# A change to a kernel

A Trainium2 kernel in raw Bass. Each change is traced through the code before it is run; then its result is given, and at the end why.

## The inputs

From the reference program:

~~~python
kernel_name = 'mk_seq_postln_d1_jaxref_r4_3b8f8a'
~~~

The reference program's inputs, by name, type and shape:

~~~text
L0_attn_hidden_states: float32 [8, 512, 512]
L0_attn_in_proj_w: float32 [2048, 512]
L0_attn_conv_w: float32 [1024, 4]
L0_attn_conv_b: float32 [1024]
L0_attn_x_proj_w: float32 [64, 1024]
L0_attn_dt_proj_w: float32 [1024, 32]
L0_attn_dt_proj_b: float32 [1024]
L0_attn_A_log: float32 [1024, 16]
L0_attn_D: float32 [1024]
L0_attn_out_proj_w: float32 [512, 1024]
L0_ffn_gate_w: float32 [8, 512]
L0_ffn_expert_w: float32 [8, 512, 512]
L0_ffn_expert_b: float32 [8, 512]
~~~

## The kernel

This version passes the check below. Parts that the changes do not touch are left out, as marked.

~~~python
from contextlib import ExitStack
import concourse.bass as bass
from concourse import mybir
ALU = mybir.AluOpType
ACT = mybir.ActivationFunctionType
F32 = mybir.dt.float32
U32 = mybir.dt.uint32
I32 = mybir.dt.int32
AX = mybir.AxisListType
P = 128
NB = 8
L = 512
DM = 512
DI = 2 * DM
NS = 16
RANK = DM // 16
TAPS = 4
NE = 8
TOP = 2
KD = DM // P
ND = DI // P
NT = L // P
KX = RANK + 2 * NS
HALF = DI // DM
EPS = 1e-5
# ... lines 26 to 83 stand in the diff
def block_of(piece):
    name = piece[0]
    if name == "z":
        return ("Wz", piece[1]), piece[2] == NT - 1
    if name == "out":
        return ("Wo", piece[1]), piece[2] == NT - 1
# ... lines 90 to 102 stand in the diff
        return k % 2, self.bank_base + k // 2 + 1
    def weights(self, block):
        s, k = self.seg.place[block]
        return s, self.w_base[s] + (k + 1)
# ... lines 107 to 122 stand in the diff
            return ctx.enter_context(nc.sbuf_tensor(name, shape, dt))
        def sem(name):
            return ctx.enter_context(nc.semaphore(name))
# ... lines 126 to 133 stand in the diff
        ones = sb("ones", [P, P])
        ramp = sb("ramp", [P, 2 * NE + NT])
        cw = sb("cw", [P, ND, TAPS])
        cb = sb("cb", [P, ND])
        dtb = sb("dtb", [P, ND])
        dskip = sb("dskip", [P, ND])
# ... lines 140 to 152 stand in the diff
        Ct = [sb(f"Ct{s}", [P, NT, NS]) for s in range(2)]
        y = [sb(f"y{s}", [P, NT, DI]) for s in range(2)]
        zs = [sb(f"zs{s}", [P, DM]) for s in range(2)]
        tokT = sb("tokT", [P, KD, L])
        res = sb("res", [P, NT, DM])
# ... lines 158 to 166 left out
        hits = sb("hits", [P, NT, NE])
        gap = sb("gap", [P, NT])
        eg = sb("eg", [P, NT])
        den = sb("den", [P, NT])
# ... lines 171 to 177 stand in the diff
        begin = sb("begin", [P, NE])
        row = sb("row", [P, NT, NE])
        hit_row = sb("hit_row", [P, NT, TOP, NE])
        place = sb("place", [P, NT, TOP], U32)
# ... lines 182 to 188 stand in the diff
        b_dram = nc.dram_tensor("b_scratch", (NB, NS, L), F32).ap()
        xs_dram = nc.dram_tensor("sorted_tokens", (TILES * P, DM), F32).ap()
        ys_dram = nc.dram_tensor("sorted_results", (TILES * P, DM), F32).ap()
        const_in = sem("const_in")
# ... lines 193 to 204 stand in the diff
        b_loaded = pair("b_loaded")
        sp_step = sem("sp_step")
        sp_ready = sem("sp_ready")
        delta_ready = sem("delta_ready")
        u_ready = sem("u_ready")
        exp_done = sem("exp_done")
        dbu_done = sem("dbu_done")
# ... lines 212 to 217 stand in the diff
        lnv_ready = sem("lnv_ready")
        rstd_ready = sem("rstd_ready")
        x1_ready = sem("x1_ready")
        route_step = sem("route_step")
        gap_ready = sem("gap_ready")
        eg_ready = sem("eg_ready")
        wt_ready = sem("wt_ready")
        hits_ready = sem("hits_ready")
        place_ready = sem("place_ready")
        owner_ready = sem("owner_ready")
# ... lines 228 to 234 stand in the diff
        out_stored = sem("out_stored")
        seen, seen_sp, seen_pool = sem("seen"), sem("seen_sp"), sem("seen_pool")
        def tok(t):
            return slice(t * P, (t + 1) * P)
        def block_src(block):
# ... lines 240 to 245 left out
            elif kind == "Wo":
                src = w_outT[cols, :]
            else:
                src = w_expT[h]
            return src.rearrange("(k p) n -> p k n", p=P)
        NCONST = 12
# ... lines 252 to 262 stand in the diff
                             (dskip[:, :], D.rearrange("(k p) -> p k", p=P)),
                             (negA[:, :, :], A_log.rearrange("(k p) n -> p k n", p=P))):
                with nc.allow_non_contiguous_dma(reason="small constants"):
                    sync.dma_start(dst, src).then_inc(const_in, 16)
            for s in range(2):
# ... lines 268 to 278 stand in the diff
                s = w.weights(("We", k))[0]
                sync.dma_start(wslot[s][:, :, :], block_src(("We", e))).then_inc(w_loaded[s], 16)
            def load_tokens(k):
                s = k % 2
                sync.dma_start(zs[s][:, :], xs_dram[k * P:(k + 1) * P, :]).then_inc(xs_in[s], 16)
# ... lines 284 to 295 stand in the diff
                elif name == "xproj":
                    s, v = w.bank(x)
                    sync.wait_ge(bank_taken[s], v)
                    sync.dma_start(b_dram[w.p], xdbl[RANK:RANK + NS, :]).then_inc(b_stored, 16)
# ... lines 300 to 324 left out
                elif used_up:
                    s, v = w.bank(x)
                    for after in w.seg.after[block]:
                        if after[0] != "We":
                            sync.wait_ge(bank_full[s], v)
                            slot = w.seg.place[block][0]
                            sync.dma_start(wslot[slot][:, :, :], block_src(after)).then_inc(w_loaded[slot], 16)
                        elif after[1] >= 2:
                            sync.wait_ge(bank_full[s], v)
                            load_expert(w, after[1])
# ... lines 335 to 355 stand in the diff
            def accumulate(dst, lhs, rhs, n):
                for k in range(n):
                    mm = nc.tensor.matmul(dst, lhs(k), rhs(k), start=(k == 0), stop=(k == n - 1))
                return mm
            def states(G, n, t, first):
                s = t % 2
                if t == 0:
                    pe.wait_ge(scan_done, G * ND + ND)
                if not (first and n == 0 and t < 2):
                    pe.wait_ge(acc_done, G * NT + (t - 1))
                for j in range(ND):
                    mm = nc.tensor.transpose(hTp[s][:, j * P:(j + 1) * P], hst[n % 2][:, j, tok(t)], ident[:, :])
                mm.then_inc(hT_done, 1)
            def piece(w, x):
# ... lines 370 to 374 left out
                if not (isinstance(v, int) and v == 1):
                    pe.wait_ge(bank_taken[s], v - 1)
                block, used_up = block_of(x)
                if block:
                    slot_w, loads = w.weights(block)
# ... lines 380 to 392 stand in the diff
                    for t in range(NT):
                        mm = nc.tensor.matmul(ps[:, t * NS:(t + 1) * NS], xdbl[0:KX, tok(t)], ident[0:KX, RANK + NS:KX], start=True, stop=True)
                elif name == "yinit":
                    j = x[1]
                    pe.wait_ge(xd_ready, w.p * ND + (j + 1))
                    for t in range(NT):
# ... lines 399 to 410 stand in the diff
                    for k in range(KD):
                        mm = nc.tensor.transpose(ps[:, tok(k)], zs[t % 2][:, tok(k)], ident[:, :])
                elif name == "out":
                    h, t = x[1], x[2]
                    sy, vy = w.bank(("yT", h, t))
                    pe.wait_ge(bank_taken[sy], vy)
# ... lines 417 to 428 left out
                elif name == "wT":
                    pe.wait_ge(wt_ready, w.e + 1)
                    for t in range(NT):
                        mm = nc.tensor.matmul(ps[0:NE, tok(t)], wt[:, t, :], ident[:, :], start=True, stop=True)
                elif name == "bias":
# ... lines 434 to 440 stand in the diff
                        mm = nc.tensor.matmul(ps[:, 0:NE], ones[:, :], hits[:, t, :], start=(t == 0), stop=(t == NT - 1))
                elif name == "rank":
                    for t in range(NT):
                        for i in range(t + 1):
                            mm = nc.tensor.matmul(ps[:, t * NE:(t + 1) * NE], (before if i == t else ones)[:, :], hits[:, i, :],
                                                  start=(i == 0), stop=(i == t))
                elif name == "xsT":
# ... lines 448 to 450 left out
                    for i in range(KD):
                        mm = nc.tensor.transpose(ps[:, tok(i)], zs[slot][:, tok(i)], ident[:, :])
                elif name == "moe":
                    k = x[1]
                    sx, vx = w.bank(("xsT", k))
                    pe.wait_ge(bank_taken[sx], vx)
# ... lines 457 to 527 stand in the diff
                        act.wait_ge(yg_done, w.e * (HALF * NT) + HALF * NT)
                    nc.scalar.activation(y[1 - w.odd][:, :, j * P:(j + 1) * P], ps[:, :].rearrange("p (t d) -> p t d", t=NT),
                                         ACT.Copy).then_inc(bank_taken[s], 1)
                    if j + 2 < ND:
                        skip_term(w, j + 2)
                elif name == "dt":
                    j, a = x[1], side[x[1] % 2]
# ... lines 535 to 552 stand in the diff
                elif name == "ln1":
                    rsqrt(w, 0)
                elif name == "ln2":
                    rsqrt(w, 1)
                elif name == "gate":
# ... lines 558 to 641 stand in the diff
            def norm(w, base, t):
                dve.wait_ge(rstd_ready, w.e * 2 + (base + 1))
                return nc.vector.tensor_scalar(res[:, t, :], res[:, t, :], mv[:, t, 0:1], rstd[:, t:t + 1], ALU.subtract, ALU.mult)
            def stats(w, base, t):
                nc.vector.bn_stats(st[:, t, :], res[:, t, :]).then_inc(st_done, 1)
# ... lines 647 to 651 left out
            def piece(w, x):
                name = x[0]
                if name in ("Ct", "out", "gate", "bias"):
                    s, v = w.bank(x)
                    ps = bank[s]
                    dve.wait_ge(bank_full[s], v)
                if name == "x":
                    j = x[1]
                    s, v = w.bank(x)
                    dve.wait_ge(bank_taken[s], v)
# ... lines 662 to 678 stand in the diff
                        dve.wait_ge(res_in, w.e * 16 + 16)
                    if h:
                        so, vo = w.bank(("out", 0, t))
                        dve.wait_ge(bank_taken[so], vo)
                    nc.vector.tensor_tensor(res[:, t, :], ps[:, :], res[:, t, :], ALU.add).then_inc(bank_taken[s], 1)
# ... lines 684 to 756 left out
                elif name == "combine":
# ... lines 758 to 761 left out
                    for c in range(TOP):
                        if c:
                            dve.wait_ge(combined, w.e * (TOP * NT) + (TOP * t + c + 1))
                        nc.vector.scalar_tensor_tensor(res[:, t, :], choices(t)[c], mix[:, t, c:c + 1], res[:, t, :],
                                                       ALU.mult, ALU.add).then_inc(combined, 1)
                    dve.wait_ge(combined, w.e * (TOP * NT) + (TOP * (t + 1) + 1))
                    stats(w, 1, t)
                elif name == "ln2":
                    aggregate(w, 1)
                elif name == "ln2x":
# ... lines 772 to 781 stand in the diff
                            dve.wait_ge(dbu_done, w.b * (NS * ND) + tile)
# ... lines 783 to 801 stand in the diff
    import concourse.bacc as bacc
    from concourse.bass_utils import run_bass_kernel_spmd
    def arr(name):
# ... lines 805 to 832 left out
~~~

## The check

Each version is built for the chip and then run in the instruction-level simulator with its race detector on. The run must end, and the outputs must be finite and agree with the reference within bounds. A version can fail by a data race, a semaphore race, a deadlock, NaN or inf, wrong values, a read of memory that it has not written, or a refusal by the build. The simulator fills memory that was never written with NaN and refuses most reads of bytes that still belong to an earlier tile.

## Change 1, to the kernel above

~~~diff
--- before.py
+++ after.py
@@ -26,58 +26,59 @@
 TILES = (TOP * L + NE * (P - 1)) // P
 FORI = 3
 USES_BANK = ("z", "yT", "out", "x1T", "gate", "count", "rank", "wT", "bias", "xsT", "moe", "x", "xproj", "Ct", "yinit", "dt")
-def half_pieces(h):
-    z, yt, out = ([(name, h, t) for t in range(NT)] for name in ("z", "yT", "out"))
-    return [z[0], z[1], yt[0], z[2], yt[1], z[3], out[0], yt[2], out[1], yt[3], out[2], out[3]]
-def each(name, n):
-    return [(name, j) for j in range(n)]
-X, YINIT, DT = each("x", ND), each("yinit", ND), each("dt", ND)
-X1T, BIAS, GATHER, COMBINE = each("x1T", NT), each("bias", NT), each("gather", NT), each("combine", NT)
-XST, MOE = each("xsT", TILES), each("moe", TILES)
-EPI_HEAD = [("load_res",)] + half_pieces(0) + half_pieces(1)
-EXPERTS = [XST[0]] + sum([[XST[k + 1], MOE[k]] for k in range(TILES - 1)], []) + [MOE[TILES - 1]]
-SORT = [("count",), ("rank",), ("place",), ("scatter",)]
-END = COMBINE + [("ln2",), ("ln2x",), ("store",)]
-PRO = [("load_hidT",)] + X + [("xsilu",), ("xproj",), ("Ct",)] + YINIT
-EPI = EPI_HEAD + [("ln1",), ("ln1x",)] + X1T + [("gate",)] + SORT + [("load_E",), ("route",), ("wT",)] \
-    + EXPERTS[:6] + BIAS + EXPERTS[6:] + GATHER
-FULL = EPI_HEAD + [("load_hidT",), ("ln1",)] + X[0:2] + [("ln1x",), X[2]] + X1T + [X[3], ("gate",), X[4]] + SORT \
-    + [X[5], ("route",), X[6], ("wT",), X[7], ("load_E",), ("xsilu",)] + BIAS + EXPERTS[:8] + [("xproj",)] + EXPERTS[8:14] \
-    + [("Ct",)] + EXPERTS[14:] + YINIT[:4] + GATHER + YINIT[4:]
-STEPS = NS * NT
-COST = {"z": 34, "x": 34, "out": 34, "moe": 34, "yT": 5, "x1T": 5, "xsT": 5, "yinit": 7, "xproj": 69, "bias": 9, "gather": 5}
-def spread(pieces, with_pro, with_epi):
-    first, last = 2, STEPS - NT
-    total = sum(COST.get(x[0], 3) for x in pieces)
-    steps, done = [[] for _ in range(STEPS)], 0
-    for x in pieces:
-        steps[first + done * (last - first) // total].append(x)
-        done += COST.get(x[0], 3)
-    for q in range(NT):
-        if with_pro:
-            steps[last + q] += DT[2 * q:2 * q + 2]
-        if with_epi:
-            steps[last + q] += END[2 * q:2 * q + 2]
-    return steps
+QUARTERS = ND // 2
+STEPS = NS * QUARTERS
+PRO = [(15, ("load_hx",)), (29, ("load_hz",)), (33, ("xproj",)), (36, ("Ct",))]
+EPI = [(0, ("load_res",)), (19, ("ln1",)), (20, ("ln1x",)), (25, ("gate",)), (27, ("count",)), (27, ("rank",)), (27, ("place",)),
+       (28, ("route",)), (30, ("wT",)), (31, ("load_E",)), (62, ("ln2",)), (63, ("ln2x",)), (63, ("store",))]
+for j in range(ND):
+    at = 17 + 8 * j // 5
+    PRO += [(at + 3, ("sig", j)), (at, ("x", j)), (36 + j, ("yinit", j)), (44 + 8 * j // 5, ("dt", j))]
+for h in range(HALF):
+    for t in range(NT):
+        at = 2 * (h * NT + t)
+        EPI += [(at, ("z", h, t)), (at + 3, ("yT", h, t)), (at + 5, ("out", h, t))]
+for t in range(NT):
+    EPI += [(22 + t // 2, ("x1T", t)), (28 + t // 2, ("scatter", t)), (46 + 3 * t, ("bias", t)), (59 + t // 2, ("gather", t)),
+            (61 + t // 2, ("combine", t))]
+for k in range(TILES):
+    at = 35 + 3 * k // 2
+    EPI += [(at - 2, ("xsT", k)), (at, ("moe", k))]
+RANK_OF = {name: r for r, name in enumerate(("sig", "yT", "xsT", "x1T", "Ct", "yinit", "count", "rank"))}
+def in_order(pieces):
+    return sorted(pieces, key=lambda x: (x[0], RANK_OF.get(x[1][0], len(RANK_OF))))
+LAG = {
+    "act": {"sig": 0, "xproj": 2, "ln1": 2, "gate": 2, "ln2": 1},
+    "dve": {"x": 2, "z": 2, "combine": 0, "ln2": 0, "ln2x": 0},
+    "pool": {"gather": 0, "dt": 2},
+}
+DEFAULT_LAG = {"pe": 0, "sp": 0, "act": 1, "dve": 1, "pool": 1}
 class Segment:
-    def __init__(self, steps, blocks, next_blocks):
+    def __init__(self, pieces, blocks, next_blocks, steps=STEPS):
+        self.pieces = in_order(pieces)
         self.steps = steps
-        flat = [x for s in steps for x in s]
-        self.use = {x: k for k, x in enumerate(x for x in flat if x[0] in USES_BANK)}
+        self.use = {x: k for k, x in enumerate(x for _, x in self.pieces if x[0] in USES_BANK)}
         self.blocks = blocks
         self.place = {x: (s, k) for s in range(2) for k, x in enumerate(blocks[s])}
         self.after = {x: (blocks[s] + next_blocks[s:s + 1])[k + 1:k + 2] for x, (s, k) in self.place.items()}
+    def parts(self, engine):
+        if not self.steps:
+            return [[x for _, x in self.pieces]]
+        steps = [[] for _ in range(self.steps)]
+        for at, x in self.pieces:
+            steps[min(self.steps - 1, at + LAG.get(engine, {}).get(x[0], DEFAULT_LAG[engine]))].append(x)
+        return steps
 def slots(*parts):
     return [sum([p[s] for p in parts], []) for s in range(2)]
 W_ZO = [[("Wz", 0), ("Wz", 1)], [("Wo", 0), ("Wo", 1)]]
 W_X = [[("Wx", 0)], [("Wx", 1)]]
 W_E = [[("We", k) for k in range(1, TILES, 2)], [("We", k) for k in range(0, TILES, 2)]]
 FIRST_X, FIRST_ZO = [("Wx", 0), ("Wx", 1)], [("Wz", 0), ("Wo", 0)]
-SEG_FIRST = Segment([PRO + DT], W_X, FIRST_X)
-SEG_PRO = Segment(spread(PRO, True, False), W_X, FIRST_ZO)
-SEG_FULL = Segment(spread(FULL, True, True), slots(W_ZO, W_X, W_E), FIRST_ZO)
-SEG_EPI = Segment(spread(EPI, False, True), slots(W_ZO, W_E), FIRST_ZO)
-SEG_LAST = Segment([EPI + END], slots(W_ZO, W_E), [])
+SEG_FIRST = Segment([x for x in PRO if x[1] != ("load_hz",)], W_X, FIRST_X, 0)
+SEG_PRO = Segment(PRO, W_X, FIRST_ZO)
+SEG_FULL = Segment(PRO + EPI, slots(W_ZO, W_X, W_E), FIRST_ZO)
+SEG_EPI = Segment(EPI + [(15, ("load_hz",))], slots(W_ZO, W_E), FIRST_ZO)
+SEG_LAST = Segment(EPI, slots(W_ZO, W_E), [], 0)
 PRO_USES, EPI_USES = len(SEG_PRO.use) // 2, len(SEG_EPI.use) // 2
 PRO_W, EPI_W = [len(x) for x in SEG_PRO.blocks], [len(x) for x in SEG_EPI.blocks]
 assert len(SEG_FULL.use) == 2 * (PRO_USES + EPI_USES)
@@ -90,13 +91,13 @@
     if name == "moe":
         return ("We", piece[1]), True
     if name == "x":
-        return ("Wx", piece[1] // 4), piece[1] % 4 == 3
+        return ("Wx", piece[1] // KD), piece[1] % KD == KD - 1
     return None, False
-LAST_READER = {block_of(x)[0]: x for x in PRO + EPI if block_of(x)[1]}
+LAST_READER = {block_of(x)[0]: x for _, x in in_order(PRO + EPI) if block_of(x)[1]}
 class When:
-    def __init__(self, seg, b, odd, e_half, p_half, bank_base, w_base):
+    def __init__(self, seg, b, odd, bank_base, w_base):
         self.seg, self.b, self.odd = seg, b, odd
-        self.e, self.p, self.e_half, self.p_half = b - 1, b + 1, e_half, p_half
+        self.e, self.p = b - 1, b + 1
         self.bank_base, self.w_base = bank_base, w_base
     def bank(self, piece):
         k = self.seg.use[piece]
@@ -107,16 +108,16 @@
 def periods(engine, period, last):
     def w_base(pros, epis):
         return [pros * PRO_W[s] + epis * EPI_W[s] for s in range(2)]
-    period(When(SEG_FIRST, -1, 1, 0, 0, 0, w_base(0, 0)))
-    period(When(SEG_PRO, 0, 0, 0, 0, PRO_USES, w_base(1, 0)))
+    period(When(SEG_FIRST, -1, 1, 0, w_base(0, 0)))
+    period(When(SEG_PRO, 0, 0, PRO_USES, w_base(1, 0)))
     per = PRO_USES + EPI_USES
     with engine.Fori(0, FORI) as i:
         for u in range(2):
-            period(When(SEG_FULL, i * 2 + (1 + u), 1 - u, i, i + 1, i * (2 * per) + (2 * PRO_USES + u * per),
+            period(When(SEG_FULL, i * 2 + (1 + u), 1 - u, i * (2 * per) + (2 * PRO_USES + u * per),
                         [i * (2 * (PRO_W[s] + EPI_W[s])) + (2 * PRO_W[s] + u * (PRO_W[s] + EPI_W[s])) for s in range(2)]))
     done = 2 * FORI
-    period(When(SEG_EPI, NB - 1, 1, (NB - 2) // 2, 0, 2 * PRO_USES + done * per, w_base(NB, done)))
-    last(When(SEG_LAST, NB, 0, (NB - 1) // 2, 0, 2 * PRO_USES + done * per + EPI_USES, w_base(NB, done + 1)))
+    period(When(SEG_EPI, NB - 1, 1, 2 * PRO_USES + done * per, w_base(NB, done)))
+    last(When(SEG_LAST, NB, 0, 2 * PRO_USES + done * per + EPI_USES, w_base(NB, done + 1)))
 def build(nc, hid, hidT, w_inT, conv_w, conv_b, w_xT, w_dtT, dt_b, A_log, D, w_outT, gateT, w_expT, exp_b, ident_c, before_c, ramp_c, out):
     with ExitStack() as ctx:
         def sb(name, shape, dt=F32):
@@ -126,8 +127,8 @@
         def pair(name):
             return [sem(f"{name}{s}") for s in range(2)]
         w_x = sb("w_x", [P, ND, KX])
-        w_dt = sb("w_dt", [RANK, DI])
-        expb = sb("expb", [NE, DM])
+        w_rows = sb("w_rows", [KX + NE, DI])
+        w_dt, expb = w_rows[0:RANK, :], w_rows[KX:KX + NE, 0:DM]
         gate = sb("gate", [P, KD, NE])
         ident = sb("ident", [P, P])
         before = sb("before", [P, P])
@@ -140,13 +141,13 @@
         negA = sb("negA", [P, ND, NS])
         eps = sb("eps", [P, 1])
         wslot = [sb(f"wslot{s}", [P, KD, DM]) for s in range(2)]
-        hT = [sb(f"hidT{s}", [P, KD, L]) for s in range(2)]
+        hT = sb("hidT", [P, KD, L])
         xpre = [sb(f"xpre{s}", [P, L + TAPS - 1]) for s in range(2)]
-        xact = sb("xact", [P, ND, L])
-        xdbl = sb("xdbl", [KX, L])
+        rows = sb("rows", [KX + NE, L])
+        xdbl, wTs = rows[0:KX, :], rows[KX:KX + NE, :]
         side = [sb(f"side{s}", [P, L]) for s in range(2)]
-        delta = sb("delta", [P, ND, L])
-        u = sb("u", [P, ND, L])
+        delta = [sb(f"delta{s}", [P, ND, L]) for s in range(2)]
+        u = [sb(f"u{s}", [P, ND, L]) for s in range(2)]
         Bbc = [sb(f"Bbc{s}", [P, L]) for s in range(2)]
         dbu = [sb(f"dbu{s}", [P, L]) for s in range(4)]
         hst = [sb(f"hst{s}", [P, ND, L]) for s in range(2)]
@@ -171,7 +172,6 @@
         mix = sb("mix", [P, NT, TOP])
         hit_w = sb("hit_w", [P, NT, TOP, NE])
         wt = sb("wt", [P, NT, NE])
-        wTs = sb("wTs", [NE, L])
         over = sb("over", [P, NE, NT])
         tiles = sb("tiles", [P, NE])
         end = sb("end", [P, NE])
@@ -182,7 +182,7 @@
         past = sb("past", [1, TILES, NE])
         owner = sb("owner", [1, TILES])
         tile_expert = sb("tile_expert", [1, TILES], I32)
-        ysb = [sb(f"ysb{s}", [P, DM]) for s in range(2)]
+        ysb = sb("ysb", [P, DM])
         dA = [ctx.enter_context(nc.psum_tensor(f"dA{s}", [P, L], F32)) for s in range(2)]
         hTp = [ctx.enter_context(nc.psum_tensor(f"hTp{s}", [P, DI], F32)) for s in range(2)]
         bank = [ctx.enter_context(nc.psum_tensor(f"bank{s}", [P, 512], F32)) for s in range(2)]
@@ -193,12 +193,13 @@
         negA_ready = sem("negA_ready")
         pads_ready = sem("pads_ready")
         w_loaded = pair("w_loaded")
-        hidT_in = pair("hidT_in")
+        hidT_in = sem("hidT_in")
         res_in = sem("res_in")
         bank_full = pair("bank_full")
         bank_taken = pair("bank_taken")
         tap_done = sem("tap_done")
         conv_done = sem("conv_done")
+        sig_step = sem("sig_step")
         x_ready = sem("x_ready")
         xd_ready = sem("xd_ready")
         b_stored = sem("b_stored")
@@ -212,6 +213,8 @@
         scan_done = sem("scan_done")
         hT_done = sem("hT_done")
         acc_done = sem("acc_done")
+        zsig_step = sem("zsig_step")
+        zy_done = sem("zy_done")
         yg_done = sem("yg_done")
         st_done = sem("st_done")
         mv_ready = sem("mv_ready")
@@ -228,7 +231,7 @@
         xs_zeroed = sem("xs_zeroed")
         scattered = sem("scattered")
         xs_in = pair("xs_in")
-        ys_stored = pair("ys_stored")
+        ys_stored = sem("ys_stored")
         gathered = sem("gathered")
         combined = sem("combined")
         out_ready = sem("out_ready")
@@ -252,11 +255,11 @@
         def tile_slot(k):
             return k % 2, k // 2 + 1, (TILES + 1 - k % 2) // 2
         def choices(t):
-            return tokT[:, t, :], (zs + ysb)[t][:, :]
+            return tokT[:, t, :], (zs[0][:, :], zs[1][:, :], ysb[:, :], xpre[0][:, TAPS - 1:])[t]
         blk = ctx.enter_context(nc.Block())
         @blk.sync
         def _(sync):
-            for dst, src in ((w_x[:, :, :], w_xT.rearrange("(k p) n -> p k n", p=P)), (w_dt[:, :], w_dtT), (expb[:, :], exp_b),
+            for dst, src in ((w_x[:, :, :], w_xT.rearrange("(k p) n -> p k n", p=P)), (w_dt, w_dtT), (expb, exp_b),
                              (gate[:, :, :], gateT.rearrange("(k p) n -> p k n", p=P)), (ident[:, :], ident_c), (before[:, :], before_c), (ramp[:, :], ramp_c),
                              (cw[:, :, :], conv_w.rearrange("(k p) n -> p k n", p=P)),
                              (cb[:, :], conv_b.rearrange("(k p) -> p k", p=P)), (dtb[:, :], dt_b.rearrange("(k p) -> p k", p=P)),
@@ -268,11 +271,9 @@
                 sync.dma_start(wslot[s][:, :, :], block_src(FIRST_X[s])).then_inc(w_loaded[s], 16)
             sync.sem_inc(out_stored, 1)
             sync.wait_ge(pads_ready, 5)
-            sync.dma_start(xs_dram.rearrange("(k p) c -> p k c", p=P), ysb[0][:, :].unsqueeze(1).broadcast_to((P, TILES, DM))).then_inc(xs_zeroed, 16)
-            def load_B(w, n):
-                if n == 0:
-                    sync.wait_ge(b_stored, w.b * 16 + 16)
-                sync.dma_start(Bbc[n % 2][:, :], b_dram[w.b, n:n + 1, :].broadcast_to((P, L))).then_inc(b_loaded[n % 2], 16)
+            sync.dma_start(xs_dram.rearrange("(k p) c -> p k c", p=P), ysb[:, :].unsqueeze(1).broadcast_to((P, TILES, DM))).then_inc(xs_zeroed, 16)
+            def load_B(b, n):
+                sync.dma_start(Bbc[n % 2][:, :], b_dram[b, n:n + 1, :].broadcast_to((P, L))).then_inc(b_loaded[n % 2], 16)
             def load_expert(w, k):
                 sync.sem_inc(seen_sp, 1)
                 e = sync.value_load(tile_expert[0:1, k:k + 1], min_val=0, max_val=NE - 1)
@@ -284,12 +285,17 @@
             def piece(w, x):
                 name = x[0]
                 block, used_up = block_of(x)
-                if name == "load_hidT":
-                    slot = 1 - w.odd
+                if name == "load_hx":
                     if w.seg is SEG_FULL:
-                        s, v = w.bank(("z", 1, NT - 1))
+                        s, v = w.bank(("z", HALF - 1, NT - 1))
                         sync.wait_ge(bank_full[s], v)
-                    sync.dma_start(hT[slot][:, :, :], hidT[w.p].rearrange("(k p) t -> p k t", p=P)).then_inc(hidT_in[slot], 16)
+                    elif w.seg is SEG_PRO:
+                        sync.wait_ge(x_ready, w.p * ND)
+                    sync.dma_start(hT[:, :, :], hidT[w.p].rearrange("(k p) t -> p k t", p=P)).then_inc(hidT_in, 16)
+                elif name == "load_hz":
+                    s, v = w.bank(("z", HALF - 1, NT - 1) if w.seg is SEG_EPI else ("x", ND - 1))
+                    sync.wait_ge(bank_full[s], v)
+                    sync.dma_start(hT[:, :, :], hidT[w.b].rearrange("(k p) t -> p k t", p=P)).then_inc(hidT_in, 16)
                 elif name == "load_res":
                     sync.wait_ge(out_stored, w.e * (16 * NT) + 1)
                     sync.dma_start(res[:, :, :], hid[w.e].rearrange("(t p) c -> p t c", p=P)).then_inc(res_in, 16)
@@ -335,21 +341,23 @@
                     if name == "moe":
                         k = x[1]
                         sync.wait_ge(bank_taken[s], v)
-                        sync.dma_start(ys_dram[k * P:(k + 1) * P, :], ysb[k % 2][:, :]).then_inc(ys_stored[k % 2], 16)
+                        sync.dma_start(ys_dram[k * P:(k + 1) * P, :], ysb[:, :]).then_inc(ys_stored, 16)
             def period(w):
-                if w.seg is not SEG_FIRST:
-                    for n in range(2):
-                        if w.seg is not SEG_PRO:
-                            sync.wait_ge(dbu_done, w.b * (NS * ND) + (n - 1) * ND)
-                        load_B(w, n)
-                for step, pieces in enumerate(w.seg.steps):
-                    n, q = step // NT, step % NT
-                    if w.seg is not SEG_FIRST and q == 0 and 1 <= n < NS - 1:
-                        sync.wait_ge(dbu_done, w.b * (NS * ND) + n * ND)
-                        load_B(w, n + 1)
+                for step, pieces in enumerate(w.seg.parts("sp")):
+                    n, q = step // QUARTERS, step % QUARTERS
+                    if w.seg.steps and q == 0:
+                        if not (w.seg is SEG_PRO and n == 0):
+                            sync.wait_ge(dbu_done, w.b * (NS * ND) + n * ND)
+                        if n + 1 < NS:
+                            load_B(w.b, n + 1)
+                        elif w.seg is not SEG_EPI:
+                            load_B(w.p, 0)
                     for x in pieces:
                         piece(w, x)
-            periods(sync, period, lambda w: [piece(w, x) for x in EPI + END])
+                if w.seg is SEG_FIRST:
+                    sync.wait_ge(b_stored, 16)
+                    load_B(w.p, 0)
+            periods(sync, period, period)
             sync.wait_ge(out_stored, 16 * NT * NB + 1)
         @blk.tensor
         def _(pe):
@@ -380,13 +388,13 @@
                     W = wslot[slot_w]
                     pe.wait_ge(w_loaded[slot_w], loads * 16)
                 if name == "x":
-                    j, slot = x[1], 1 - w.odd
+                    j = x[1]
                     if j == 0:
-                        pe.wait_ge(hidT_in[slot], w.p_half * 16 + 16)
-                    mm = accumulate(ps[:, :], lambda k: W[:, k, tok(j % 4)], lambda k: hT[slot][:, k, :], KD)
+                        pe.wait_ge(hidT_in, 16 if w.seg is SEG_FIRST else w.p * 32)
+                    mm = accumulate(ps[:, :], lambda k: W[:, k, tok(j % KD)], lambda k: hT[:, k, :], KD)
                 elif name == "xproj":
                     pe.wait_ge(x_ready, w.p * ND + ND)
-                    mm = accumulate(ps[0:KX, :], lambda k: w_x[:, k, :], lambda k: xact[:, k, :], ND)
+                    mm = accumulate(ps[0:KX, :], lambda k: w_x[:, k, :], lambda k: u[1 - w.odd][:, k, :], ND)
                 elif name == "Ct":
                     sx, vx = w.bank(("xproj",))
                     pe.wait_ge(bank_taken[sx], vx)
@@ -399,12 +407,12 @@
                         mm = nc.tensor.transpose(ps[:, tok(t)], side[j % 2][:, tok(t)], ident[:, :])
                 elif name == "dt":
                     j = x[1]
-                    mm = nc.tensor.matmul(ps[:, :], w_dt[0:RANK, j * P:(j + 1) * P], xdbl[0:RANK, :], start=True, stop=True)
+                    mm = nc.tensor.matmul(ps[:, :], w_dt[:, j * P:(j + 1) * P], xdbl[0:RANK, :], start=True, stop=True)
                 elif name == "z":
-                    slot, t = 1 - w.odd, x[2]
+                    t = x[2]
                     if x[1] == 0 and t == 0:
-                        pe.wait_ge(hidT_in[slot], w.e_half * 16 + 16)
-                    mm = accumulate(ps[:, :], lambda k: hT[slot][:, k, tok(t)], lambda k: W[:, k, :], KD)
+                        pe.wait_ge(hidT_in, 2 * NB * 16 if w.seg is SEG_LAST else w.e * 32 + 48)
+                    mm = accumulate(ps[:, :], lambda k: hT[:, k, tok(t)], lambda k: W[:, k, :], KD)
                 elif name == "yT":
                     h, t = x[1], x[2]
                     pe.wait_ge(yg_done, w.e * (HALF * NT) + (h * NT + t + 1))
@@ -434,7 +442,7 @@
                     t = x[1]
                     sy, vy = w.bank(("wT",))
                     pe.wait_ge(bank_taken[sy], vy)
-                    mm = nc.tensor.matmul(ps[:, :], wTs[0:NE, tok(t)], expb[0:NE, :], start=True, stop=True)
+                    mm = nc.tensor.matmul(ps[:, :], wTs[:, tok(t)], expb, start=True, stop=True)
                 elif name == "count":
                     pe.wait_ge(hits_ready, w.e + 1)
                     for t in range(NT):
@@ -457,71 +465,63 @@
                     mm = accumulate(ps[:, :], lambda i: tokT[:, i, tok(k % NT)], lambda i: W[:, i, :], KD)
                 mm.then_inc(bank_full[s], 1)
             def period(w):
-                first = isinstance(w.b, int) and w.b == 0
-                for step, pieces in enumerate(w.seg.steps):
-                    n, q = step // NT, step % NT
-                    if w.seg is not SEG_FIRST:
-                        if n == 0:
-                            if not first and q < 2:
-                                for t in (2 * q, 2 * q + 1):
-                                    states(w.b * NS - 1, NS - 1, t, False)
-                        else:
-                            states(w.b * NS + (n - 1), n - 1, q, first)
+                first = w.seg is SEG_PRO
+                for step, pieces in enumerate(w.seg.parts("pe")):
+                    n, q = step // QUARTERS, step % QUARTERS
+                    if w.seg.steps and not (first and n == 0):
+                        for t in ((), (0, 1), (2,), (3,))[q]:
+                            states(w.b * NS + (n - 1), (n - 1) % NS, t, first)
                     for x in pieces:
                         piece(w, x)
             def last(w):
                 for t in range(NT):
                     states(NB * NS - 1, NS - 1, t, False)
-                for x in EPI + END:
-                    piece(w, x)
+                period(w)
             pe.wait_ge(const_in, 16 * NCONST)
             pe.wait_ge(pads_ready, 5)
             periods(pe, period, last)
         @blk.scalar
         def _(act):
+            nc.scalar.preload_act_table_set("natural_log_exp_and_others")
             act.wait_ge(const_in, 16 * NCONST)
             nc.scalar.activation(negA[:, :, :], negA[:, :, :], ACT.Exp).then_inc(negA_ready, 1)
             act.wait_ge(negA_ready, 2)
             act.wait_ge(pads_ready, 3)
             def skip_term(w, j):
                 act.wait_ge(x_ready, w.p * ND + (j + 1))
-                nc.scalar.activation(side[j % 2][:, :], xact[:, j, :], ACT.Copy, scale=dskip[:, j:j + 1]).then_inc(xd_ready, 1)
+                nc.scalar.activation(side[j % 2][:, :], u[1 - w.odd][:, j, :], ACT.Copy, scale=dskip[:, j:j + 1]).then_inc(xd_ready, 1)
             def rsqrt(w, base):
                 act.wait_ge(mv_ready, w.e * (2 * NT) + (base + 1) * NT)
                 nc.scalar.activation(lnv[:, :], mv[:, :, 1], ACT.Ln, bias=eps[:, 0:1]).then_inc(lnv_ready, 1)
                 act.wait_ge(lnv_ready, w.e * 2 + (base + 1))
                 nc.scalar.activation(rstd[:, :], lnv[:, :], ACT.Exp, scale=-0.5).then_inc(rstd_ready, 1)
-            def table(name):
-                nc.scalar.preload_act_table_set(name)
             def piece(w, x):
                 name = x[0]
-                if name in ("z", "xsilu"):
-                    table("silu_and_others")
-                elif name in ("ln1", "ln2") or x == ("dt", 0):
-                    table("natural_log_exp_and_others")
                 if name in ("x", "xproj", "yinit", "dt", "z", "yT", "x1T", "wT", "xsT", "moe"):
                     s, v = w.bank(x)
                     ps = bank[s]
                     act.wait_ge(bank_full[s], v)
                 if name == "x":
                     j = x[1]
-                    if not (isinstance(w.p, int) and w.p == 0 and j < 2):
-                        act.wait_ge(conv_done, w.p * ND + (j - 1))
-                    if not (isinstance(w.p, int) and w.p == 0):
-                        act.wait_ge(u_ready, w.p * ND)
-                    nc.scalar.activation(xact[:, j, :], ps[:, :], ACT.Identity, bias=cb[:, j:j + 1], scale=cw[:, j, TAPS - 1:TAPS])
+                    if not (w.seg is SEG_FIRST and j < 2):
+                        act.wait_ge(x_ready, w.p * ND + (j - 1))
+                    nc.scalar.activation(u[1 - w.odd][:, j, :], ps[:, :], ACT.Identity, bias=cb[:, j:j + 1], scale=cw[:, j, TAPS - 1:TAPS])
                     nc.scalar.activation(xpre[j % 2][:, TAPS - 1:], ps[:, :], ACT.Copy).then_inc(bank_taken[s], 1)
-                elif name == "xsilu":
-                    for j in range(ND):
-                        act.wait_ge(conv_done, w.p * ND + (j + 1))
-                        nc.scalar.activation(xact[:, j, :], xact[:, j, :], ACT.Silu).then_inc(x_ready, 1)
-                    table("exp_and_others")
-                    for j in range(2):
-                        skip_term(w, j)
+                elif name == "sig":
+                    j, base = x[1], w.p * (3 * ND) + 3 * x[1]
+                    a = xpre[j % 2][:, TAPS - 1:]
+                    act.wait_ge(conv_done, w.p * ND + (j + 1))
+                    nc.scalar.activation(a, u[1 - w.odd][:, j, :], ACT.Exp, scale=-1.0).then_inc(sig_step, 1)
+                    act.wait_ge(sig_step, base + 1)
+                    nc.scalar.activation(a, a, ACT.Ln, bias=1.0).then_inc(sig_step, 1)
+                    act.wait_ge(sig_step, base + 2)
+                    nc.scalar.activation(a, a, ACT.Exp, scale=-1.0).then_inc(sig_step, 1)
                 elif name == "xproj":
                     if not (isinstance(w.p, int) and w.p == 0):
                         act.wait_ge(b_stored, w.p * 16)
-                    nc.scalar.activation(xdbl[:, :], ps[0:KX, :], ACT.Copy).then_inc(bank_taken[s], 1)
+                    nc.scalar.activation(xdbl, ps[0:KX, :], ACT.Copy).then_inc(bank_taken[s], 1)
+                    for j in range(2):
+                        skip_term(w, j)
                 elif name == "yinit":
                     j = x[1]
                     if w.seg is SEG_FULL:
@@ -535,18 +535,24 @@
                     if not (isinstance(w.p, int) and w.p == 0 and j < 2):
                         act.wait_ge(delta_ready, w.p * ND + (j - 1))
                     nc.scalar.activation(a[:, :], ps[:, :], ACT.Abs, bias=dtb[:, j:j + 1]).then_inc(sp_step, 1)
-                    if w.seg is not SEG_FIRST:
-                        act.wait_ge(exp_done, w.b * (NS * ND) + ((NS - 1) * ND + j + 1))
-                    nc.scalar.activation(delta[:, j, :], ps[:, :], ACT.Relu, bias=dtb[:, j:j + 1]).then_inc(bank_taken[s], 1)
+                    nc.scalar.activation(delta[1 - w.odd][:, j, :], ps[:, :], ACT.Relu, bias=dtb[:, j:j + 1]).then_inc(bank_taken[s], 1)
                     act.wait_ge(sp_step, w.p * (2 * ND) + (2 * j + 1))
                     nc.scalar.activation(a[:, :], a[:, :], ACT.Exp, scale=-1.0).then_inc(sp_step, 1)
                     act.wait_ge(sp_step, w.p * (2 * ND) + (2 * j + 2))
                     nc.scalar.activation(a[:, :], a[:, :], ACT.Ln, bias=1.0).then_inc(sp_ready, 1)
                 elif name == "z":
-                    if x[1:] == (0, 0):
+                    i = x[1] * NT + x[2]
+                    if i == 0:
                         act.wait_ge(combined, w.e * (TOP * NT) + 1)
-                    nc.scalar.activation(zs[x[2] % 2][:, :], ps[:, :], ACT.Silu).then_inc(bank_taken[s], 1)
-                    table("exp_and_others")
+                    else:
+                        act.wait_ge(yg_done, w.e * (HALF * NT) + i)
+                    base = w.e * (2 * HALF * NT) + 2 * i
+                    nc.scalar.activation(zs[i % 2][:, :], ps[:, :], ACT.Copy)
+                    nc.scalar.activation(ysb[:, :], ps[:, :], ACT.Exp, scale=-1.0).then_inc(bank_taken[s], 1)
+                    act.wait_ge(bank_taken[s], v)
+                    nc.scalar.activation(ysb[:, :], ysb[:, :], ACT.Ln, bias=1.0).then_inc(zsig_step, 1)
+                    act.wait_ge(zsig_step, base + 1)
+                    nc.scalar.activation(ysb[:, :], ysb[:, :], ACT.Exp, scale=-1.0).then_inc(zsig_step, 1)
                 elif name in ("yT", "x1T", "xsT"):
                     t = x[-1] % NT
                     nc.scalar.activation(tokT[:, :, tok(t)], ps[:, :].rearrange("p (k t) -> p k t", k=KD), ACT.Copy).then_inc(bank_taken[s], 1)
@@ -558,84 +564,86 @@
                     act.wait_ge(gap_ready, w.e + 1)
                     nc.scalar.activation(eg[:, :], gap[:, :], ACT.Exp).then_inc(eg_ready, 1)
                 elif name == "moe":
-                    slot, come, tiles_in = tile_slot(x[1])
-                    if come > 1:
-                        act.wait_ge(ys_stored[slot], w.e * (16 * tiles_in) + 16 * (come - 1))
-                    nc.scalar.activation(ysb[slot][:, :], ps[:, :], ACT.Copy).then_inc(bank_taken[s], 1)
+                    k = x[1]
+                    if k:
+                        act.wait_ge(ys_stored, w.e * (16 * TILES) + 16 * k)
+                    nc.scalar.activation(ysb[:, :], ps[:, :], ACT.Copy).then_inc(bank_taken[s], 1)
                 elif name == "wT":
-                    nc.scalar.activation(wTs[:, :], ps[0:NE, :], ACT.Copy).then_inc(bank_taken[s], 1)
+                    nc.scalar.activation(wTs, ps[0:NE, :], ACT.Copy).then_inc(bank_taken[s], 1)
             def period(w):
-                for step, pieces in enumerate(w.seg.steps):
-                    n, q = step // NT, step % NT
-                    if w.seg is not SEG_FIRST:
+                for step, pieces in enumerate(w.seg.parts("act")):
+                    n, q = step // QUARTERS, step % QUARTERS
+                    if w.seg.steps:
                         for j in (2 * q, 2 * q + 1):
                             if n == 0:
                                 act.wait_ge(u_ready, w.b * ND + (j + 1))
-                            if not (isinstance(w.b, int) and w.b == 0 and n == 0 and j < 2):
+                            if not (w.seg is SEG_PRO and n == 0 and j < 2):
                                 act.wait_ge(scan_done, w.b * (NS * ND) + (n * ND + j - 1))
-                            nc.scalar.activation(dA[j % 2][:, :], delta[:, j, :], ACT.Exp, scale=negA[:, j, n:n + 1]).then_inc(exp_done, 1)
+                            nc.scalar.activation(dA[j % 2][:, :], delta[w.odd][:, j, :], ACT.Exp, scale=negA[:, j, n:n + 1]).then_inc(exp_done, 1)
                     for x in pieces:
                         piece(w, x)
-            periods(act, period, lambda w: [piece(w, x) for x in EPI + END])
+            periods(act, period, period)
         @blk.gpsimd
         def _(pool):
             def piece(w, x):
                 if x[0] == "scatter":
-                    pool.wait_ge(place_ready, w.e + 1)
-                    pool.sem_inc(seen_pool, 1)
-                    for t in range(NT):
-                        for c in range(TOP):
-                            nc.gpsimd.indirect_dma_start(xs_dram[:, :], bass.IndirectOffsetOnAxis(ap=place[:, t, c:c + 1], axis=0),
-                                                         res[:, t, :], None).then_inc(scattered, 16)
+                    t = x[1]
+                    if t == 0:
+                        pool.wait_ge(place_ready, w.e + 1)
+                        pool.sem_inc(seen_pool, 1)
+                    for c in range(TOP):
+                        nc.gpsimd.indirect_dma_start(xs_dram[:, :], bass.IndirectOffsetOnAxis(ap=place[:, t, c:c + 1], axis=0),
+                                                     res[:, t, :], None).then_inc(scattered, 16)
                 elif x[0] == "gather":
                     t = x[1]
                     if t == 0:
-                        for k in range(2):
-                            slot, _, tiles_in = tile_slot(k)
-                            pool.wait_ge(ys_stored[slot], w.e * (16 * tiles_in) + 16 * tiles_in)
-                            pool.sem_inc(seen_pool, 1)
+                        pool.wait_ge(ys_stored, w.e * (16 * TILES) + 16 * TILES)
+                        pool.sem_inc(seen_pool, 1)
                     for c in range(TOP):
                         nc.gpsimd.indirect_dma_start(choices(t)[c], None, ys_dram[:, :],
                                                      bass.IndirectOffsetOnAxis(ap=place[:, t, c:c + 1], axis=0)).then_inc(gathered, 16)
+                elif x[0] == "sig":
+                    j, x_j = x[1], u[1 - w.odd][:, x[1], :]
+                    pool.wait_ge(sig_step, w.p * (3 * ND) + 3 * (j + 1))
+                    nc.gpsimd.tensor_tensor(x_j, x_j, xpre[j % 2][:, TAPS - 1:], ALU.mult).then_inc(x_ready, 1)
                 elif x[0] == "dt":
                     delta_of(w, x[1])
             def delta_of(w, j):
+                d, x_j = delta[1 - w.odd][:, j, :], u[1 - w.odd][:, j, :]
                 pool.wait_ge(sp_ready, w.p * ND + (j + 1))
-                nc.gpsimd.tensor_tensor(delta[:, j, :], delta[:, j, :], side[j % 2][:, :], ALU.add).then_inc(delta_ready, 1)
+                nc.gpsimd.tensor_tensor(d, d, side[j % 2][:, :], ALU.add).then_inc(delta_ready, 1)
                 pool.wait_ge(delta_ready, w.p * ND + (j + 1))
-                if w.seg is not SEG_FIRST:
-                    pool.wait_ge(dbu_done, w.b * (NS * ND) + ((NS - 1) * ND + j + 1))
-                nc.gpsimd.tensor_tensor(u[:, j, :], delta[:, j, :], xact[:, j, :], ALU.mult).then_inc(u_ready, 1)
+                nc.gpsimd.tensor_tensor(x_j, d, x_j, ALU.mult).then_inc(u_ready, 1)
             def period(w):
-                for step, pieces in enumerate(w.seg.steps):
-                    n, q = step // NT, step % NT
-                    if w.seg is not SEG_FIRST:
+                for step, pieces in enumerate(w.seg.parts("pool")):
+                    n, q = step // QUARTERS, step % QUARTERS
+                    if w.seg.steps:
                         if q == 0:
                             pool.wait_ge(b_loaded[n % 2], w.b * (16 * NS // 2) + 16 * (n // 2 + 1))
                         for j in (2 * q, 2 * q + 1):
                             if n == 0:
                                 pool.wait_ge(u_ready, w.b * ND + (j + 1))
-                            if not (isinstance(w.b, int) and w.b == 0 and n == 0 and j < 4):
+                            if not (w.seg is SEG_PRO and n == 0 and j < 4):
                                 pool.wait_ge(scan_done, w.b * (NS * ND) + (n * ND + j - 3))
-                            nc.gpsimd.tensor_tensor(dbu[j % 4][:, :], u[:, j, :], Bbc[n % 2][:, :], ALU.mult).then_inc(dbu_done, 1)
+                            nc.gpsimd.tensor_tensor(dbu[j % 4][:, :], u[w.odd][:, j, :], Bbc[n % 2][:, :], ALU.mult).then_inc(dbu_done, 1)
                     for x in pieces:
                         piece(w, x)
             pool.wait_ge(xs_zeroed, 16)
-            periods(pool, period, lambda w: [piece(w, x) for x in EPI + END])
+            periods(pool, period, period)
         @blk.vector
         def _(dve):
             for s in range(2):
                 nc.vector.memset(xpre[s][:, 0:TAPS - 1], 0.0).then_inc(pads_ready, 1)
             dve.sem_inc(combined, 1)
             nc.vector.memset(eps[:, :], EPS).then_inc(pads_ready, 1)
-            nc.vector.memset(ysb[0][:, :], 0.0).then_inc(pads_ready, 1)
+            nc.vector.memset(ysb[:, :], 0.0).then_inc(pads_ready, 1)
             nc.vector.memset(ones[:, :], 1.0).then_inc(pads_ready, 1)
             dve.wait_ge(negA_ready, 1)
             nc.vector.tensor_scalar(negA[:, :, :], negA[:, :, :], -1.0, None, ALU.mult).then_inc(negA_ready, 1)
-            def states(step, t, n, odd, first):
-                dve.wait_ge(hT_done, step * NT + (t + 1))
+            def states(G, n, t, odd, first):
+                dve.wait_ge(hT_done, G * NT + (t + 1))
                 if not (first and n == 0):
-                    dve.wait_ge(acc_done, step * NT + (t + 1 - NT))
+                    dve.wait_ge(acc_done, G * NT + (t + 1 - NT))
                 nc.vector.scalar_tensor_tensor(y[odd][:, t, :], hTp[t % 2][:, :], Ct[odd][:, t, n:n + 1], y[odd][:, t, :],
                                                ALU.mult, ALU.add).then_inc(acc_done, 1)
             ROUTE_STEPS = 2 * NT + 12
@@ -662,17 +670,22 @@
                     for k in range(TAPS - 1):
                         if k:
                             dve.wait_ge(tap_done, w.p * (2 * ND) + (2 * j + k))
-                        tap = nc.vector.scalar_tensor_tensor(xact[:, j, :], xpre[j % 2][:, k:k + L], cw[:, j, k:k + 1], xact[:, j, :], ALU.mult, ALU.add)
+                        x_j = u[1 - w.odd][:, j, :]
+                        tap = nc.vector.scalar_tensor_tensor(x_j, xpre[j % 2][:, k:k + L], cw[:, j, k:k + 1], x_j, ALU.mult, ALU.add)
                         tap.then_inc(conv_done if k == TAPS - 2 else tap_done, 1)
                 elif name == "Ct":
                     nc.vector.tensor_copy(Ct[1 - w.odd][:, :, :], ps[:, 0:NT * NS].rearrange("p (t n) -> p t n", t=NT)).then_inc(bank_taken[s], 1)
                 elif name == "z":
                     h, t = x[1], x[2]
+                    i = w.e * (HALF * NT) + (h * NT + t)
                     s, v = w.bank(x)
                     dve.wait_ge(bank_taken[s], v)
                     if h == 0:
                         dve.wait_ge(acc_done, w.e * (NS * NT) + (NS - 1) * NT + t + 1)
-                    nc.vector.tensor_tensor(zs[t % 2][:, :], zs[t % 2][:, :], y[1 - w.odd][:, t, h * DM:(h + 1) * DM], ALU.mult).then_inc(yg_done, 1)
+                    nc.vector.tensor_tensor(zs[t % 2][:, :], zs[t % 2][:, :], y[1 - w.odd][:, t, h * DM:(h + 1) * DM], ALU.mult).then_inc(zy_done, 1)
+                    dve.wait_ge(zy_done, i + 1)
+                    dve.wait_ge(zsig_step, i * 2 + 2)
+                    nc.vector.tensor_tensor(zs[t % 2][:, :], zs[t % 2][:, :], ysb[:, :], ALU.mult).then_inc(yg_done, 1)
                 elif name == "out":
                     h, t = x[1], x[2]
                     if h == 0 and t == 0:
@@ -772,10 +785,10 @@
                     for t in range(NT):
                         norm(w, 1, t).then_inc(out_ready, 1)
             def period(w):
-                first = isinstance(w.b, int) and w.b == 0
-                for step, pieces in enumerate(w.seg.steps):
-                    n, q = step // NT, step % NT
-                    if w.seg is not SEG_FIRST:
+                first = w.seg is SEG_PRO
+                for step, pieces in enumerate(w.seg.parts("dve")):
+                    n, q = step // QUARTERS, step % QUARTERS
+                    if w.seg.steps:
                         for j in (2 * q, 2 * q + 1):
                             tile = n * ND + j + 1
                             dve.wait_ge(exp_done, w.b * (NS * ND) + tile)
@@ -783,19 +796,17 @@
                             if not (first and n < 2):
                                 dve.wait_ge(hT_done, w.b * (NS * NT) + (n - 1) * NT)
                             nc.vector.tensor_tensor_scan(hst[n % 2][:, j, :], dA[j % 2][:, :], dbu[j % 4][:, :], 0.0, ALU.mult, ALU.add).then_inc(scan_done, 1)
-                        if n == 0:
-                            if not first and q < 2:
-                                for t in (2 * q, 2 * q + 1):
-                                    states(w.b * NS - 1, t, NS - 1, 1 - w.odd, False)
-                        else:
-                            states(w.b * NS + (n - 1), q, n - 1, w.odd, first)
                     for x in pieces:
                         piece(w, x)
+                    if w.seg.steps:
+                        m, t = (n - 1, q - 1) if q else (n - 2, NT - 1)
+                        if not (first and m < 0):
+                            states(w.b * NS + m, m % NS, t, w.odd if m >= 0 else 1 - w.odd, first and m == 0)
             def last(w):
+                states(NB * NS - 2, NS - 2, NT - 1, 1, False)
                 for t in range(NT):
-                    states(NB * NS - 1, t, NS - 1, 1, False)
-                for x in EPI + END:
-                    piece(w, x)
+                    states(NB * NS - 1, NS - 1, t, 1, False)
+                period(w)
             periods(dve, period, last)
 def kernel(**inputs):
     import numpy as np
~~~

### Trace

1. Hunks in order:
- Schedule: the hand-ordered lists become `(at, piece)` pairs in `PRO` and `EPI`, sorted by `in_order`, then placed per engine by `parts(engine)` with `LAG`.
- `When`/`periods`: the half counters go; bank and weight bases stay.
- Buffers: `w_rows` holds `w_dt` and `expb`; `rows` holds `xdbl` and `wTs`; one `hidT`; one `ysb`; `delta` and `u` doubled; `xact` gone.
- Semaphores: single `hidT_in` and `ys_stored`; new `sig_step`, `zsig_step`, `zy_done`.
- SP: `load_hx`, `load_hz`, and `load_B` issued one state ahead.
- PE, ACT, Pool, DVE: the new names, SiLU from Exp/Ln/Exp, scatter split per `t`, states moved by quarter.

2. Bank counts. PRO uses are x 8, xproj, Ct, yinit 8, dt 8 = 26, half 13. `TILES` = 2040//128 = 15. EPI uses are z, yT, out 24, x1T 4, gate, count, rank, wT 4, bias 4, xsT and moe 30 = 66, half 33. FULL has 92 = 2*(13+33), so the assert holds and every segment starts at an even use.

3. Row packing. KX = 32+32 = 64, so `wTs` and `expb` both start at partition 64 with 8 rows, and both matmul operands lie on one row group. `xdbl` and `w_dt` start at 0. The ACT copy `ps[0:NE, :]` to `wTs` moves from partition 0 to 64, both quadrant starts. `xdbl` and `wTs` share no byte.

4. Single `hidT`. FIRST brings `hidT_in` to 16. PRO's `load_hx` gives 32, and the x wait is `w.p * 32` = 32. Its `load_hz` gives 48, and z with e=0 waits `0*32+48`. FULL b=6 ends at 240; EPI waits 6*32+48 = 240, then its own `load_hz` gives 256 = `2*NB*16` for LAST. Each reload waits for `bank_full` of the last reader, or for `x_ready` in PRO. Closed.

5. SiLU of x. ACT x(j) waits `x_ready, w.p*ND+(j-1)`, so Pool has finished with `xpre[j%2]` from j-2. In FIRST the sort gives x0, x1, sig0, x2: sig0 and x2 both have at=20, and sig has rank 0. x2 waits for 1, which Pool's sig0 posts. x7 (28) follows sig5 (28). DVE taps finish (`conv_done`) before ACT overwrites `xpre`. Closed.

6. Gate z. ACT z(i) waits `yg_done` i, so `ysb` is free. `zs[i%2]` was also read by PE's yT(i-2); ACT evacuates yT(i-2) at step 2(i-2)+3+1 = 2i, before z(i) at 2i+1, so its `bank_full` wait closes that. DVE waits `zy_done` i+1 and `zsig_step` 2i+2 before the second product. For i=0 the `combined` wait frees `zs`, `ysb` and `xpre[0]` from the previous gathers.

7. States. PE does t=0,1 at q=1, t=2 at q=2, t=3 at q=3. DVE does t=q-1 after its pieces, and t=3 at the next q=0. PE's t=1 needs `acc_done` G*4, the previous t=3, which DVE does at q=0. Scan n waits `hT_done` through state n-2. The wait cycle does not close here.

8. `load_B`. Is the B row of the next batch in DRAM when loaded? SP's `xproj` piece issues the store `b_dram[w.p]` at step 33. At n=15 `load_B(w.p, 0)` reads it after waiting only for `dbu_done`. The old `sync.wait_ge(b_stored, w.b * 16 + 16)` is gone; only FIRST keeps a `b_stored` wait. ACT's `xproj` waits `w.p*16`, the earlier batches. The Trainium skill's DMA page says that two DMAs on one queue are not ordered without the completion semaphore. By that rule this may be an unordered pair; 27 steps of state work and other B loads on the same queue lie between. Whether lines 300 to 324 hold a wait is not shown. It stands as a possible data race.

9. Sort order on ties. `in_order` sorts by `(at, rank)`, and `RANK_OF` names only sig, yT, xsT, x1T, Ct, yinit, count, rank. Everything else gets 8, and Python's sort keeps insertion order. Does a consumer on one engine come before its producer?
- `EPI` starts with a literal list holding `(19, ("ln1",))` and `(62, ("ln2",))`; the loops append `out` and `combine` after it.
- `out(1,3)`: at = 2*(1*4+3) = 14, and `at + 5` = 19. `ln1` is also 19. Both rank 8, so `ln1` comes first.
- `combine(2)` and `combine(3)`: 61 + 1 = 62, equal to `ln2`, so `ln2` comes first.

10. DVE lags. `ln1` and `out` both take the default 1, so step 20 holds `ln1` then `out(1,3)`. `ln2` and `combine` both have lag 0, so step 62 holds `ln2`, then combine 2 and 3. LAST's flat list has the same two inversions.

11. What this does on DVE. `ln2` calls `aggregate(w, 1)`. The statistics come from `stats(w, 1, t)` inside `combine`, which increments `st_done`. The body of `aggregate` is left out; it is the natural waiter on `st_done`, since ACT's `rsqrt` waits only `mv_ready` and no printed line waits `st_done`. With combine 2 and 3 behind it in the same in-order stream, `st_done` stops at base + 6 of 8. The wait cannot be met by any other engine.

12. The same for `ln1`. It needs the statistics of all four token tiles, and tile 3's last residual add, `res[:, t, :]` of `out(1,3)`, is issued by DVE after `ln1`. If `aggregate` waits for four `st_done`, DVE stops at step 20 of the first FULL period. ACT then has no `mv_ready` for `ln1` and no further `scan_done`; Pool and PE stop behind them. The old lists put `ln1` after `half_pieces(1)` and `ln2` after all of `COMBINE`, so the inversion is new. Without that wait the layer norm would read tile 3's statistics before they are written.

13. Other ties. `count`, `rank`, `place` at 27 keep order. `store` follows `ln2x` at 63. `xproj` at 33 precedes Ct at 36. `gather` ends at 60, before combine at 61. moe(k) follows xsT(k) by two steps. `ysb` for moe k waits `ys_stored` 16k. No other inversion appears.

14. Weighing. The inverted `ln1`/`out(1,3)` and `ln2`/`combine` pairs stop DVE on every schedule, given the wait that `st_done` exists for. The missing `b_stored` wait falls earlier in time, in PRO, but depends on how same-queue DMAs are treated. The forecast is a hang in the first FULL period, with the DRAM race as the second candidate.

Verdict before the run: it deadlocks (chance of passing: 5 in 100).

### Result

The version deadlocked.

~~~text
DeadlockException: Deadlock detected!
simulate(): machine quiescent with 23 timeline(s) still parked — deadlock:
  core 0 I-11629: parked on SemWait { wait: SyncWait { sync_type: semaphore, id: 113, ant_name: Some("sig_step"), wait_mode: sem_ge_reg, wait_value: None, wait_reg: Some("Pool_tmp_11626") }, receive_overhead_ns: 35 }
  core 0 I-14566: parked on SemWait { wait: SyncWait { sync_type: semaphore, id: 131, ant_name: Some("st_done"), wait_mode: sem_ge_reg, wait_value: None, wait_reg: Some("DVE_tmp_14200") }, receive_overhead_ns: 11 }
  core 0 I-18564: parked on SemWait { wait: SyncWait { sync_type: semaphore, id: 124, ant_name: Some("dbu_done"), wait_mode: sem_ge_reg, wait_value: None, wait_reg: Some("SP_tmp_214") }, receive_overhead_ns: 0 }
  core 0 I-3272: parked on SemWait { wait: SyncWait { sync_type: semaphore, id: 127, ant_name: Some("acc_done"), wait_mode: sem_ge_reg, wait_value: None, wait_reg: Some("PE_tmp_3258") }, receive_overhead_ns: 29 }
[cut]
~~~

## Trying a fix

Steps 9 to 12 found it: the Vector engine's park on `st_done` is `ln1` standing before `out(1,3)` at 19; Pool's on `sig_step` follows. Ranking `ln1` and `ln2` behind ties supplies the statistics first. Step 8's missing `b_stored` wait is mended too.

~~~diff
--- before.py
+++ after.py
@@ -47,5 +47,5 @@
 RANK_OF = {name: r for r, name in enumerate(("sig", "yT", "xsT", "x1T", "Ct", "yinit", "count", "rank"))}
 def in_order(pieces):
-    return sorted(pieces, key=lambda x: (x[0], RANK_OF.get(x[1][0], len(RANK_OF))))
+    return sorted(pieces, key=lambda x: (x[0], RANK_OF.get(x[1][0], len(RANK_OF)) + (x[1][0] in ("ln1", "ln2"))))
 LAG = {
     "act": {"sig": 0, "xproj": 2, "ln1": 2, "gate": 2, "ln2": 1},
@@ -352,4 +352,5 @@
                             load_B(w.b, n + 1)
                         elif w.seg is not SEG_EPI:
+                            sync.wait_ge(b_stored, w.p * 16 + 16)
                             load_B(w.p, 0)
                     for x in pieces:
~~~

`out(1,3)` now precedes `ln1` at 19, and `combine(2)` and `combine(3)` precede `ln2` at 62, in stepped and flat segments alike; neither layer norm uses a bank, so the bank counts stay. The `b_stored` wait counts a store issued at step 33, before the load at step 60, so it can be met. A race in the reused `ysb`, `zs` or `xpre` that the deadlock hid is the remaining risk; the printed waits seem to cover these. Chance of passing: 77 in 100.

The patched version passed the check.

The run confirms that the order the sort now gives removes the hang; it ran no chip. The `in_order` hunk cures the fault and keeps slots and lags; listing `ln1` and `ln2` after the loops would also do. No run tested the `b_stored` hunk alone. Calling that wait missing guesses at left-out SP lines; the hunk makes SP wait for the store before `load_B(w.p, 0)` and the pieces behind it.

## Why change 1 failed

The rule comes from code and message: a wait cannot precede its only producer in one stream. The kernel before the change listed `("ln1",)` after `half_pieces(1)` and `("ln2",)` after `COMBINE`, and that list order protected both. The Trainium skill's TensorE page calls VectorE's queue strict FIFO, so a chip would hang too; not run.

The trace in hindsight. Steps 9 to 12 decided it, with the tie at 19, the shared step 20 and the wait on `st_done`. In step 11, `rsqrt` also waits `lnv_ready`, which ACT posts itself. Steps 11 and 12 rested on the left-out body of `aggregate` and, for `ln1`, on the call of `stats(w, 0, t)`, which no printed line shows; the message settles that the DVE does wait on `st_done`. The `ln2` inversion is real, but this run did not reach it: Pool's park on `sig_step` lies in a `sig` piece, the last of which stands at Pool's step 32, long before `ln2` at 62.

The doubt of step 8, `load_B(w.p, 0)` without a printed `b_stored` wait, is not in the message. The patched version adds the wait, and its pass does not show whether the check would have failed without it. On a chip the skill's DMA page asks for the completion semaphore; whether a left-out SP line already waited for it is not shown.

To carry over. When a hand-ordered list becomes a sort by time slot, write out for each in-order engine the order that slot, tie-break and lag give, in the stepped and the flat segments. Where only pieces of that same engine can meet a wait, check that they all stand before the piece that waits; ties are the first place to look.
